# A change to a kernel

A Trainium2 kernel in raw Bass. Each change is traced through the code before it is run; then its result is given, and at the end why.

## The inputs

From the reference program:

~~~python
kernel_name = 'mk_conv_preact_d4_conv_nhwc768_r4_266d65'
~~~

The reference program's inputs, by name, type and shape:

~~~text
x: float32 [8, 32, 32, 192]
L0_conv_rope: float32 [1024, 32]
L0_conv_qkv_w: float32 [192, 576]
L0_conv_qkv_b: float32 [576]
L0_conv_proj_w: float32 [192, 192]
L0_conv_proj_b: float32 [192]
L1_conv_in_proj_w: float32 [192, 192]
L1_conv_conv_w: float32 [96, 1, 3, 3]
L1_conv_conv_b: float32 [96]
L1_conv_x_proj_w: float32 [4, 44, 96]
L1_conv_dt_projs_w: float32 [4, 96, 12]
L1_conv_dt_projs_b: float32 [4, 96]
L1_conv_A_logs: float32 [384, 16]
L1_conv_Ds: float32 [384]
L1_conv_out_norm_g: float32 [96]
L1_conv_out_norm_b: float32 [96]
L1_conv_out_proj_w: float32 [192, 96]
L2_conv_qkv_w: float32 [576, 192]
L2_conv_qkv_b: float32 [576]
L2_conv_proj_w: float32 [192, 192]
L2_conv_proj_b: float32 [192]
L2_conv_rel_pos_h: float32 [27, 16]
L2_conv_rel_pos_w: float32 [27, 16]
L3_conv_w_qkv: float32 [192, 576]
L3_conv_w_out: float32 [192, 192]
~~~

## The kernel

This version passes the check below. Parts that the changes do not touch are left out, as marked.

~~~python
from contextlib import ExitStack
import numpy as np
import concourse.bass as bass
from concourse import mybir
F32 = mybir.dt.float32
F32R = mybir.dt.float32r
BF16 = mybir.dt.bfloat16
ALU = mybir.AluOpType
ACT = mybir.ActivationFunctionType
AX = mybir.AxisListType
B, H, W, C = 8, 32, 32, 192
N = H * W
NH, HD = 12, 16
CP = 96
NC = C // CP
P = 128
NT = N // P
HF = 512
NHF = N // HF
NBUF = 4
HC = NH // NC
QR = 3 * HD
TWO = (2, 1)
THREE = (3, 2, 1)
BR = sum(THREE) * HD
DR = QR + 2 * W
VC = 32
MR, MB = 2, 3
GROUP = 6
A_LOG_MAX = 84.0
CONSTANTS = 41
KD, NS, R = 4, 16, 12
DB = P // NS
NG = CP // DB
FOLDS = 32 // DB
BANDS = CP // 32
HSS, HCS = 3, 6
WIN = 7
KROWS = 10
STORED = {"A": (16 * 6, 16 * 6), "C": (16 * 10, 16 * 6), "D": (16 * 4, 16 * 4)}
FIRST_STORED = {L: (q // 2, k // 2) for L, (q, k) in STORED.items()}
HEAD_IN = {"A": 16 * 2 * len(THREE), "C": 16 * (2 * len(THREE) + len(TWO)), "D": 16 * 2 * len(TWO)}
MAX_IN = {"A": 16 * MB, "C": 16 * MB, "D": 16 * MR}
OUT_IN = 16 * 2 * NHF
BACK_IN = 16 * HC
ROWS_IN = 16 * 2 * NBUF
BIG = -2.0 ** 100
FR = P // W
def constants():
# ... lines 50 to 82 left out
    c["lorows"] = lo
    return c
ATTN = ("A", "C", "D")
BIASED = ("A", "C")
class Space:
    pass
class NormSignals:
    def __init__(self, sem, L):
        self.stats = sem(f"{L}_stats")
        self.stat_sums = sem(f"{L}_stat_sums")
        self.var = sem(f"{L}_var")
        self.rstd = sem(f"{L}_rstd")
        self.xn = sem(f"{L}_xn")
class AttentionSignals(NormSignals):
    def __init__(self, sem, L):
        NormSignals.__init__(self, sem, L)
        self.qk_ps = sem(f"{L}_qk_ps")
        self.raw = sem(f"{L}_raw")
        if L == "A":
            self.rot_ps = sem(f"{L}_rot_ps")
        self.split = sem(f"{L}_split")
        self.v_ps = sem(f"{L}_v_ps")
        self.v_used = sem(f"{L}_v_used")
        self.s_ps = sem(f"{L}_s_ps")
        self.mx_used = sem(f"{L}_mx_used")
        self.mt = sem(f"{L}_mt")
        self.nm = sem(f"{L}_nm")
        self.nm_in = sem(f"{L}_nm_in")
        self.st_ps = sem(f"{L}_st_ps")
        self.pt = sem(f"{L}_pt")
        self.pt_used = sem(f"{L}_pt_used")
        self.oe = sem(f"{L}_oe")
        self.os = sem(f"{L}_os")
        self.o_in = sem(f"{L}_o_in")
        self.rdn = sem(f"{L}_rdn")
        self.rd_out = sem(f"{L}_rd_out")
        self.rb_in = sem(f"{L}_rb_in")
        self.oc = [sem(f"{L}_oc{i}") for i in range(NC)]
        self.proj_ps = sem(f"{L}_proj_ps")
        self.x_done = sem(f"{L}_x_done")
        if L == "C":
            self.rq_ps = sem(f"{L}_rq_ps")
            self.rq_hi = sem(f"{L}_rq_hi")
            self.rq = sem(f"{L}_rq")
        self.stored = [sem(f"{L}_stored{i}") for i in range(2)]
        self.heads = [sem(f"{L}_heads{i}") for i in range(2)]
class ScanSignals(NormSignals):
    def __init__(self, sem, L):
        NormSignals.__init__(self, sem, L)
        self.xz_ps = sem(f"{L}_xz_ps")
        self.xh = sem(f"{L}_xh")
        self.z_gate = sem(f"{L}_z_gate")
        self.z_used = sem(f"{L}_z_used")
        self.u_conv = sem(f"{L}_u_conv")
        self.u_gate = sem(f"{L}_u_gate")
        self.u = sem(f"{L}_u")
        self.dtp_ps = sem(f"{L}_dtp_ps")
        self.mag = sem(f"{L}_mag")
        self.relu = sem(f"{L}_relu")
        self.dtp_used = sem(f"{L}_dtp_used")
        self.ex = sem(f"{L}_ex")
        self.ex1 = sem(f"{L}_ex1")
        self.ln = sem(f"{L}_ln")
        self.soft = sem(f"{L}_soft")
        self.dt_hi = sem(f"{L}_dt_hi")
        self.du_hi = sem(f"{L}_du_hi")
        self.dt_lo = sem(f"{L}_dt_lo")
        self.du_lo = sem(f"{L}_du_lo")
        self.brep_ps = sem(f"{L}_brep_ps")
        self.brep = sem(f"{L}_brep")
        self.crep_ps = sem(f"{L}_crep_ps")
        self.crep = sem(f"{L}_crep")
        self.dt_ps = sem(f"{L}_dt_ps")
        self.da = sem(f"{L}_da")
        self.du_ps = sem(f"{L}_du_ps")
        self.bt = sem(f"{L}_bt")
        self.h = sem(f"{L}_h")
        self.hc = sem(f"{L}_hc")
        self.y = sem(f"{L}_y")
        self.ysb = sem(f"{L}_ysb")
        self.mean_ps = sem(f"{L}_mean_ps")
        self.sq = sem(f"{L}_sq")
        self.var_ps = sem(f"{L}_var_ps")
        self.rln = sem(f"{L}_rln")
        self.yz = sem(f"{L}_yz")
        self.out_ps = sem(f"{L}_out_ps")
def allocate(nc, ctx):
    m = Space()
    def sb(stack, name, shape, dt=F32):
        return stack.enter_context(nc.sbuf_tensor(name, shape, dt))
    def ps(name, shape):
        return ctx.enter_context(nc.psum_tensor(name, shape, F32))
    m.ring = ps("ring", [P, SLOTS, N])
    m.s1 = m.ring[:, 0, :].rearrange("p (a n) -> p a n", a=2)
    m.s2 = m.ring[:, 1:SLOTS, :]
    m.px = ps("px", [P, 2, HF])
    m.x = sb(ctx, "x", [CP, NC, N])
    m.xn = sb(ctx, "xn", [CP, NC, N])
    m.gn = sb(ctx, "gn", [CP, NC, 2, 6])
    m.mv = sb(ctx, "mv", [CP, NC, 2])
    m.gs = sb(ctx, "gs", [CP, NC, 2])
    m.gt = sb(ctx, "gt", [CP, NC])
    m.gv = sb(ctx, "gv", [CP, NC])
    m.gl = sb(ctx, "gl", [CP, NC])
    m.gr = sb(ctx, "gr", [CP, NC])
    m.eps = sb(ctx, "eps", [CP, 1])
    m.ident = sb(ctx, "ident", [P, P])
    m.group = sb(ctx, "group", [CP, CP])
    m.mean = sb(ctx, "mean", [CP, CP])
    m.rot = sb(ctx, "rot", [CP, CP])
    m.qb = [sb(ctx, f"qb{i}", [BR + MB, N], BF16) for i in range(NBUF)]
    m.kb = [sb(ctx, f"kb{i}", [BR + MB, N], BF16) for i in range(NBUF)]
    m.hot = sb(ctx, "hot", [P, N], F32R)
    m.vo = sb(ctx, "vo", [P, NT, NH, VC])
    m.w = {}
    for L in ATTN:
        m.w[L] = Space()
        m.w[L].qkv = sb(ctx, f"qkv_w{L}", [CP, NC, 3 * C])
        m.w[L].proj = sb(ctx, f"proj_w{L}", [CP, NC, C])
        if L in BIASED:
            m.w[L].qkb = sb(ctx, f"qk_b{L}", [CP, 4])
            m.w[L].vb = sb(ctx, f"v_b{L}", [P, 2, NH, HD])
            m.w[L].pb = sb(ctx, f"proj_b{L}", [CP, NC])
    m.relh = sb(ctx, "relh", [QR, H, H], F32R)
    m.relw = sb(ctx, "relw", [QR, W, W], F32R)
    m.inw = sb(ctx, "inw", [CP, NC, C])
    m.outw = sb(ctx, "outw", [CP, C])
    m.convw = sb(ctx, "convw", [CP, 9])
    m.convb = sb(ctx, "convb", [CP, 1])
    m.wdt = sb(ctx, "wdt", [CP, KD, CP])
    m.xbw = sb(ctx, "xbw", [CP, KD, P])
    m.xcw = sb(ctx, "xcw", [CP, KD, P])
    m.dtb = sb(ctx, "dtb", [CP, KD])
    m.arow = sb(ctx, "arow", [P, KD * NG])
    m.dskip = sb(ctx, "dskip", [CP, KD])
    m.diag = sb(ctx, "diag", [CP, CP])
    m.spread = sb(ctx, "spread", [CP, NG, P], F32R)
    m.fold = sb(ctx, "fold", [P, FOLDS, 32])
    m.lorows = sb(ctx, "lorows", [QR, 1])
    m.lng = sb(ctx, "lng", [CP, 1])
    m.lnb = sb(ctx, "lnb", [CP, 1])
    with ExitStack() as stage:
        m.hot_in = sb(stage, "hot_in", [P, N])
        m.far_in = sb(stage, "far_in", [DR - QR, N])
        m.near_in = sb(stage, "near_in", [DR - QR + MR, N])
        m.far_rows = sb(stage, "far_rows", [DR - QR, N], F32R)
        m.near_rows = sb(stage, "near_rows", [DR - QR + MR, N], F32R)
        m.spread_in = sb(stage, "spread_in", [CP, NG, P])
        m.xdtw = sb(stage, "xdtw", [R, KD, CP])
        m.dtw = sb(stage, "dtw", [R, KD, CP])
        m.rel_in = [sb(stage, f"rel_in{i}", [QR, H, H]) for i in range(2)]
    attn = ExitStack()
# ... lines 235 to 261 left out
    with ExitStack() as scan:
# ... lines 263 to 269 left out
        m.duh = [sb(scan, f"duh{i}", [CP, 2, N], F32R) for i in range(2)]
        m.brep = [sb(scan, f"brep{i}", [P, N]) for i in range(2)]
        m.crep = [sb(scan, f"crep{i}", [P, N]) for i in range(2)]
        m.hs = [sb(scan, f"hs{i}", [P, N]) for i in range(HSS)]
        m.hc = [sb(scan, f"hc{i}", [P, N]) for i in range(HCS)]
    m.qd = nc.dram_tensor("q_split", (2, C, N), F32, kind="Internal").ap()
    m.kd = nc.dram_tensor("k_split", (2, C, N), F32, kind="Internal").ap()
    m.qp = nc.dram_tensor("q_parts", (3, C, N), BF16, kind="Internal").ap()
    m.kp = nc.dram_tensor("k_parts", (3, C, N), BF16, kind="Internal").ap()
    m.far = nc.dram_tensor("far_rounded", (DR - QR, N), F32, kind="Internal").ap()
    m.near = nc.dram_tensor("near_rounded", (DR - QR + MR, N), F32, kind="Internal").ap()
    m.rd = nc.dram_tensor("reciprocals", (NC, NT * HC, P), F32, kind="Internal").ap()
    def sem(name):
        return ctx.enter_context(nc.semaphore(name))
# ... lines 284 to 296 left out
    m.s["B"] = ScanSignals(sem, "B")
    return m
def norm_vector(nc, dve, m, L, b):
    s = m.s[L]
# ... lines 301 to 306 left out
    nc.vector.drain()
    nc.vector.tensor_tensor(m.gt[:], m.mv[:, :, 0], m.mv[:, :, 0], ALU.mult)
    nc.vector.drain()
    nc.vector.tensor_tensor(m.mv[:, :, 1], m.mv[:, :, 1], m.gt[:], ALU.add).then_inc(s.stats, 1)
    dve.wait_ge(s.stat_sums, b + 1)
    nc.vector.tensor_copy(m.gs[:], m.px[0:CP, 1, 0:2 * NC].rearrange("p (c s) -> p c s", c=NC))
    nc.vector.drain()
    nc.vector.tensor_tensor(m.gt[:], m.gs[:, :, 0], m.gs[:, :, 0], ALU.mult)
    nc.vector.drain()
    nc.vector.tensor_tensor(m.gv[:], m.gs[:, :, 1], m.gt[:], ALU.subtract).then_inc(s.var, 1)
    dve.wait_ge(s.rstd, b + 1)
    for c in range(NC):
        nc.vector.tensor_scalar(m.xn[:, c, :], m.x[:, c, :], m.gs[:, c, 0:1], m.gr[:, c:c + 1],
                                ALU.subtract, ALU.mult).then_inc(s.xn, 1)
def norm_scalar(nc, act, m, L, b):
    s = m.s[L]
    act.wait_ge(s.var, b + 1)
    nc.scalar.activation(m.gl[:], m.gv[:], ACT.Ln, bias=m.eps[:, 0:1])
    nc.scalar.drain()
    nc.scalar.activation(m.gr[:], m.gl[:], ACT.Exp, scale=-0.5).then_inc(s.rstd, 1)
def norm_tensor(nc, pe, m, L, b):
    s = m.s[L]
    pe.wait_ge(s.stats, b + 1)
    nc.tensor.matmul(m.px[0:CP, 1, 0:2 * NC], m.group[:], m.mv[:].rearrange("p c s -> p (c s)"),
                     start=True, stop=True).then_inc(s.stat_sums, 1)
def flat(ps):
    return ps.rearrange("p a n -> p (a n)")
SLOTS = 3
STEPS = {"A": NT, "C": NT, "D": NT // 2}
UNITS = {L: NH * n for L, n in STEPS.items()}
LEAD = {"A": 13, "C": 13, "D": 8}
PTB = 4
JOBS = [(0, 0), (1, 0), (0, 1), (1, 1)]
def spans(L):
    if L == "D":
        keys = [(W * min(max(FR * t - WIN // 2, 0), H - KROWS), W * KROWS) for t in range(NT)]
        queries = [(P * min(max(t - 1, 0), NT - 3), 3 * P) for t in range(NT)]
    else:
        keys = queries = [(0, N)] * NT
    return keys, queries
def relatives(L, n):
    if L != "C":
        return []
    if n == 0:
        return [(0, 0), (0, 1)]
    h, left = divmod(n + 4, STEPS[L])
    return [(h, left)] if 0 < h < NH and left < 2 else []
def maxima_ready(L, n):
    return n % STEPS[L] == 0 and 0 < n <= UNITS[L]
def ring(L):
    units = []
    for n in range(UNITS[L] + LEAD[L]):
        for h, axis in relatives(L, n):
            units.append(("relative", h, axis))
        if n < UNITS[L]:
            units.append(("scores", n))
        if maxima_ready(L, n):
            units.append(("maxima", n // STEPS[L] - 1))
        if n >= LEAD[L]:
            units.append(("weights", n - LEAD[L]))
    return units
def slots(L):
    return {unit: i % SLOTS for i, unit in enumerate(ring(L))}
def by_image(ap, axis):
    return ap.rearrange("p (c r) -> p r c", r=H) if axis else ap.rearrange("p (r c) -> p r c", r=H)
def settle(eng, m):
    eng.sem_inc(m.settled, 1)
def attn_tensor(nc, pe, m, L, b):
# ... lines 375 to 379 left out
    for i, (which, c) in enumerate(JOBS):
# ... lines 381 to 389 left out
        if L == "A":
# ... lines 391 to 393 left out
            for f in range(NHF):
                last = nc.tensor.matmul(m.s1[0:CP, f, :], m.rot[:], m.raw[i % 2][:, f * HF:(f + 1) * HF],
                                        start=True, stop=True)
            last.then_inc(s.rot_ps, 1)
# ... lines 398 to 412 left out
    def claim(unit):
        i = place[unit]
        if i >= SLOTS:
# ... lines 416 to 422 left out
            else:
                pe.wait_ge(s.rq, 2 * (NH * b + old[1]) + old[2] + 1)
        return m.ring[:, i % SLOTS, :]
    def arrived(h):
        pe.wait_ge(s.heads[h % 2], HEAD_IN[L] * (NH // 2 * b + h // 2 + 1))
    def relative(h, axis):
        out = claim(("relative", h, axis))
        if axis == 0:
            arrived(h)
        settle(pe, m)
        table = (m.relh, m.relw)[axis]
        qs = m.qs[h % NBUF]
        for r in range(H):
            q = qs[0:QR, r:N:W] if axis else qs[0:QR, r * W:(r + 1) * W]
            last = nc.tensor.matmul(out[0:H, r * W:(r + 1) * W], table[:, r, :], q, start=True, stop=True)
        last.then_inc(s.rq_ps, 1)
# ... lines 439 to 460 left out
    def maxima(h):
        out = claim(("maxima", h))
        pe.wait_ge(s.mx_used, total * b + steps * (h + 1))
        nc.tensor.transpose(out[0:NT, 0:P], m.mx[h % 2][:], m.ident[:]).then_inc(s.mt, 1)
# ... lines 465 to 482 left out
    def seen_by(parity, f):
        return [t for t in range(parity, NT, 2) if queries[t][0] < (f + 1) * HF and sum(queries[t]) > f * HF]
    def values(h, i):
        unit = steps * h + (i if L == "D" else 2 * i + 1)
# ... lines 487 to 519 left out
    for kc in range(NC):
        pe.wait_ge(s.oc[kc], b + 1)
        for c in range(NC):
            for f in range(NHF):
                out = m.s1[0:CP, f, :] if c == 0 else m.s2[0:CP, 0, f * HF:(f + 1) * HF]
                last = nc.tensor.matmul(out, w.proj[:, kc, c * CP:(c + 1) * CP],
                                        m.ocm[:, kc, f * HF:(f + 1) * HF], start=kc == 0, stop=kc == NC - 1)
            if kc == NC - 1:
                last.then_inc(s.proj_ps, 1)
def attn_scalar(nc, act, m, L, b):
# ... lines 530 to 534 left out
    for i, (which, c) in enumerate(JOBS):
# ... lines 536 to 539 left out
        if L in BIASED:
            nc.scalar.activation(m.raw[i % 2][:], m.s2[0:CP, i % 2, :], ACT.Identity,
                                 bias=w.qkb[:, 2 * which + c:2 * which + c + 1], scale=scale).then_inc(s.raw, 1)
        else:
            nc.scalar.activation(m.raw[i % 2][:], m.s2[0:CP, i % 2, :], ACT.Copy).then_inc(s.raw, 1)
    if L == "C":
        for i in range(2):
            act.wait_ge(s.stored[i], STORED[L][i] * (b + 1))
    def relative(h, axis):
        act.wait_ge(s.rq_ps, 2 * (NH * b + h) + axis + 1)
        nc.scalar.activation(m.rq[h % NBUF][axis * H:(axis + 1) * H, :].rearrange("p (r c) -> p r c", r=H),
                             by_image(m.ring[0:H, slot[("relative", h, axis)], :], axis), ACT.Copy).then_inc(s.rq_hi, 1)
    def weights(g):
        act.wait_ge(s.st_ps, total * b + g + 1)
        if g >= PTB:
            act.wait_ge(s.pt_used, total * b + g - PTB + 1)
        ps, pt = m.ring[:, slot[("weights", g)], :], m.pt[g % PTB][:]
        if L == "D":
            nq = queries[0][1]
            ps = ps.rearrange("p (a n) -> p a n", a=2)[:, :, 0:nq]
            pt = pt[:, 0:2 * nq].rearrange("p (a n) -> p a n", a=2)
        nc.scalar.activation(pt, ps, ACT.Exp, scale=1.0 if L == "C" else HD ** -0.5).then_inc(s.pt, 1)
    def outputs(h):
        act.wait_ge(s.pt_used, total * b + steps * (h + 1))
        if h >= 2:
            act.wait_ge(s.os, NH * b + h - 1)
        nc.scalar.activation(m.oe[h % 2][:, 0, :], m.px[0:64, h % 2, :], ACT.Copy)
        nc.scalar.activation(m.oe[h % 2][:, 1, :], m.px[64:P, h % 2, :], ACT.Copy).then_inc(s.oe, 1)
    for n in range(total + lead):
        for h, axis in relatives(L, n):
# ... lines 570 to 576 left out
def attn_vector(nc, dve, m, L, b):
# ... lines 578 to 584 left out
    for i, (which, c) in enumerate(JOBS):
        dve.wait_ge(s.raw, 4 * b + i + 1)
        src = m.raw[i % 2]
        if L == "A":
            nc.vector.tensor_tensor(m.ra[:], src[:], m.cos[:], ALU.mult)
            dve.wait_ge(s.rot_ps, 4 * b + i + 1)
            nc.vector.tensor_tensor(m.rs[:], flat(m.s1[0:CP, :, :]), m.sin[:], ALU.mult)
            nc.vector.drain()
            nc.vector.tensor_tensor(src[:], m.ra[:], m.rs[:], ALU.add)
# ... lines 594 to 620 left out
    def relative(h, axis):
        dve.wait_ge(s.rq_hi, 2 * (NH * b + h) + axis + 1)
        rq = m.rq[h % NBUF]
        hi = rq[axis * H:(axis + 1) * H, :].bitcast(F32).rearrange("p (r c) -> p r c", r=H)
        lo = rq[(axis + 2) * H:(axis + 3) * H, :].rearrange("p (r c) -> p r c", r=H)
        nc.vector.tensor_tensor(lo, by_image(m.ring[0:H, slot[("relative", h, axis)], :], axis), hi,
                                ALU.subtract).then_inc(s.rq, 1)
    def scores(n):
        h, i = divmod(n, steps)
        dve.wait_ge(s.s_ps, total * b + n + 1)
        if i == 0 and h >= 2:
            dve.wait_ge(s.mt, NH * b + h - 1)
        ps = m.ring[:, slot[("scores", n)], :]
        if L == "D":
            out = m.mx[h % 2][:, 2 * i:2 * i + 2]
            ps = ps.rearrange("p (a n) -> p a n", a=2)[:, :, 0:keys[0][1]]
        else:
            out = m.mx[h % 2][:, i:i + 1]
        nc.vector.tensor_reduce(out, ps, AX.X, ALU.max).then_inc(s.mx_used, 1)
    def negated(h):
# ... lines 641 to 644 left out
        if L == "D":
            nc.vector.tensor_scalar(m.nm[:, 0, :], mt, -1.0, None, ALU.mult)
            nc.vector.drain()
            nc.vector.scalar_tensor_tensor(m.nm[:, 1, :], mt, -1.0, m.nm[:, 0, :].bitcast(F32),
                                           ALU.mult, ALU.subtract).then_inc(s.nm, 1)
        else:
            nc.vector.tensor_scalar(m.nb[:, 0, :], mt, -1.0, None, ALU.mult)
            nc.vector.drain()
            nc.vector.scalar_tensor_tensor(m.nr[:], mt, -1.0, m.nb[:, 0, :], ALU.mult, ALU.subtract)
            nc.vector.drain()
            nc.vector.tensor_copy(m.nb[:, 1, :], m.nr[:])
            nc.vector.drain()
            nc.vector.tensor_tensor(m.nb[:, 2, :], m.nr[:], m.nb[:, 1, :], ALU.subtract).then_inc(s.nm, 1)
    def reciprocals(c):
        dve.wait_ge(s.o_in, OUT_IN * (NH * b + HC * (c + 1)))
        nc.vector.reciprocal(m.rdn[c][:], m.dn[c][:]).then_inc(s.rdn, 1)
# ... lines 661 to 674 left out
    dve.wait_ge(s.rb_in, BACK_IN * (NC * b + NC))
    nc.vector.tensor_tensor(m.ocm[:, 1, :], m.ocm[:, 1, :], m.rb[:, 1, :], ALU.mult).then_inc(s.oc[1], 1)
    for c in range(NC):
        dve.wait_ge(s.proj_ps, NC * b + c + 1)
        psum = flat(m.s1[0:CP, :, :]) if c == 0 else m.s2[0:CP, 0, :]
        if L in BIASED:
            nc.vector.scalar_tensor_tensor(m.x[:, c, :], psum, w.pb[:, c:c + 1], m.x[:, c, :],
# ... lines 682 to 684 left out
    nc.vector.drain()
def attn_pool(nc, pool, m, L, b):
    s = m.s[L]
    for h in range(NH):
        pool.wait_ge(s.oe, NH * b + h + 1)
        if h >= 2:
            pool.wait_ge(s.o_in, OUT_IN * (NH * b + h - 1))
        nc.gpsimd.tensor_tensor(m.os[h % 2][:], m.oe[h % 2][:, 0, :], m.oe[h % 2][:, 1, :],
                                ALU.add).then_inc(s.os, 1)
        if h == NH - 2:
            pool.wait_ge(s.rb_in, BACK_IN * (NC * b + 1))
            nc.gpsimd.tensor_tensor(m.ocm[:, 0, :], m.ocm[:, 0, :], m.rb[:, 0, :], ALU.mult).then_inc(s.oc[0], 1)
def attn_sync(nc, sp, m, L, b):
    s = m.s[L]
    steps, total = STEPS[L], UNITS[L]
    def split(i, which, c):
        sp.wait_ge(s.split, 4 * b + i + 1)
        rows = slice(c * CP, (c + 1) * CP)
        if L == "D" or (L == "C" and which == 0):
            for part, src in enumerate((m.hi, m.lo)):
                sp.dma_start((m.qd, m.kd)[which][part, rows, :], src[i % 2][:].bitcast(F32)) \
                    .then_inc(s.stored[i % 2], 16)
        if L != "D":
            for part in range(3):
                sp.dma_start((m.qp, m.kp)[which][part, rows, :], m.part[i % 2][:, part, :]) \
                    .then_inc(s.stored[i % 2], 16)
# ... lines 711 to 722 left out
                if side == "q":
                    parts = src[0:n, row:row + HD, :]
                else:
                    parts = src[part:part + 1, row:row + HD, :].broadcast_to([n, HD, N])
                if src in (m.qd, m.kd):
                    to = to.bitcast(F32)
                sp.dma_start(to, parts).then_inc(s.heads[h % 2], 16)
                r += n
    def maxima(h):
        sp.wait_ge(s.nm, NH * b + h + 1)
        u = h % NBUF
        for r in range(MR if L == "D" else MB):
            if L == "D":
                dst, src = m.qs[u][DR + r:DR + r + 1, :].bitcast(F32), m.nm[:, r, :].bitcast(F32)
            else:
                dst, src = m.qb[u][BR + r:BR + r + 1, :], m.nb[:, r, :]
            sp.dma_start(dst.rearrange("r (t n) -> r t n", t=NT), src).then_inc(s.nm_in, 16)
    def store(h):
        sp.wait_ge(s.os, NH * b + h + 1)
        if h >= 1:
            settle(sp, m)
            sp.wait_ge(s.o_in, OUT_IN * (NH * b + h))
        c, i = divmod(h, HC)
        for f in range(NHF):
            o = m.os[h % 2][32 * f:32 * f + HD, :]
            sp.dma_start(m.ocm[HD * i:HD * (i + 1), c, f * HF:(f + 1) * HF], o).then_inc(s.o_in, 16)
            total_row = m.os[h % 2][32 * f + HD:32 * f + HD + 1, :].rearrange("r (t n) -> r t n", t=NT // 2)
            rows = slice(NT * i + NT // 2 * f, NT * i + NT // 2 * (f + 1))
            sp.dma_start(m.dn[c][rows, :], total_row).then_inc(s.o_in, 16)
    def back(c):
        sp.wait_ge(s.rdn, NC * b + c + 1)
        sp.dma_start(m.rd[c], m.rdn[c][:]).then_inc(s.rd_out, 16)
    def spread(c):
        sp.wait_ge(s.rd_out, 16 * (NC * b + c + 1))
        if c == 1:
            settle(sp, m)
            sp.wait_ge(s.rb_in, BACK_IN * (NC * b + 1))
        for i in range(HC):
            src = m.rd[c:c + 1, NT * i:NT * (i + 1), :].rearrange("c t n -> c (t n)").broadcast_to([HD, N])
            sp.dma_start(m.rb[HD * i:HD * (i + 1), c, :], src).then_inc(s.rb_in, 16)
    for i in range(2):
        split(i, *JOBS[i])
    for i in range(2):
        sp.wait_ge(s.stored[i], STORED[L][i] * b + FIRST_STORED[L][i])
    load(0)
    for i in range(2, 4):
        split(i, *JOBS[i])
    load(1)
    for h in (2, 3):
        sp.wait_ge(s.heads[h % 2], HEAD_IN[L] * (NH // 2 * b + 1))
        load(h)
    for i in range(2):
        sp.wait_ge(s.stored[i], STORED[L][i] * (b + 1))
    maxima(0)
    for h in range(NH):
        if h + 1 < NH:
            maxima(h + 1)
        if h >= 1:
            store(h - 1)
        if h == NH - 3:
            back(0)
        if h == NH - 2:
            spread(0)
        if L == "C" and 2 <= h < 2 + NBUF:
            sp.dma_start(m.qs[h - 2][QR:DR, :].bitcast(F32), m.far).then_inc(m.rows_in, 16)
            sp.dma_start(m.ks[h - 2][QR:DR + MR, :].bitcast(F32), m.near).then_inc(m.rows_in, 16)
        if h + NBUF < NH:
            sp.wait_ge(s.st_ps, total * b + steps * (h + 1))
            load(h + NBUF)
    store(NH - 1)
    back(1)
    spread(1)
TILES = KD * NG
PER = NG // BANDS
ORDER = [PER * band + v for v in range(PER) for band in range(BANDS)]
def scan_order(ap, k):
    return ap[:, ::-1] if k >= 2 else ap
def steps_of(ap, k, f0, f1):
    if k % 2 == 0:
        return scan_order(ap, k)[:, f0 * HF:f1 * HF]
    columns = ap.rearrange("p (h w) -> p w h", h=H)
    if k >= 2:
        columns = columns[:, ::-1, ::-1]
    return columns[:, f0 * W // 2:f1 * W // 2, :]
def scan_tensor(nc, pe, m, b):
    s = m.s["B"]
    norm_tensor(nc, pe, m, "B", b)
    pe.wait_ge(s.xn, NC * b + NC)
    for o in range(2):
        for f in range(NHF):
            for kc in range(NC):
                last = nc.tensor.matmul(m.s2[0:CP, o, f * HF:(f + 1) * HF], m.inw[:, kc, o * CP:(o + 1) * CP],
                                        m.xn[:, kc, f * HF:(f + 1) * HF], start=kc == 0, stop=kc == NC - 1)
        last.then_inc(s.xz_ps, 1)
    pe.wait_ge(s.u, b + 1)
    for f in range(NHF):
        nc.tensor.matmul(m.px[0:CP, f, :], m.diag[:], m.u[:, f * HF:(f + 1) * HF],
                         start=True, stop=False, skip_group_check=True)
    def project(k, wt, rows, f, ready):
        nc.tensor.matmul(m.s1[0:rows, f, :], wt[:, k, :], steps_of(m.u[:], k, f, f + 1),
                         start=True, stop=True).then_inc(ready, 1)
    def spread_dt(i):
        k, j = divmod(i, NG)
        if j == 0:
            pe.wait_ge(s.dt_lo, KD * b + k + 1)
        if i == 1:
            pe.wait_ge(s.z_used, b + 1)
        if i >= 2:
            pe.wait_ge(s.h, TILES * b + i - 1)
        for f in range(NHF):
            for part in range(2):
                last = nc.tensor.matmul(m.s2[:, i % 2, f * HF:(f + 1) * HF], m.spread[:, ORDER[j], :],
                                        m.dth[k % 2][:, part, f * HF:(f + 1) * HF], start=part == 0, stop=part == 1)
        last.then_inc(s.dt_ps, 1)
    def spread_du(i, halves):
        k, j = divmod(i, NG)
        if j == 0:
            pe.wait_ge(s.du_lo, KD * b + k + 1)
        for f in halves:
            for part in range(2):
                last = nc.tensor.matmul(m.s1[:, f, :], m.spread[:, ORDER[j], :],
                                        m.duh[k % 2][:, part, f * HF:(f + 1) * HF], start=part == 0, stop=part == 1)
            last.then_inc(s.du_ps, 1)
    def fold(i, f):
        pe.wait_ge(s.hc, TILES * b + i + 1)
        for t in range(i - BANDS + 1, i + 1):
            k, j = divmod(t, NG)
            v, band = divmod(j, BANDS)
            hc = scan_order(m.hc[t % HCS], k)
            if k % 2 == 0:
                rhs = hc[:, f * HF:(f + 1) * HF]
            else:
                rhs = hc.rearrange("p (w h) -> p h w", h=H)[:, f * H // 2:(f + 1) * H // 2, :]
            last = nc.tensor.matmul(m.px[32 * band:32 * (band + 1), f, :], m.fold[:, v, :], rhs, start=False,
                                    stop=t >= TILES - BANDS, skip_group_check=True)
        last.then_inc(s.y, 1)
    for f in range(NHF):
        project(0, m.wdt, CP, f, s.dtp_ps)
    pe.wait_ge(s.dtp_used, NHF * KD * b + NHF)
    for f in range(NHF):
        project(0, m.xbw, P, f, s.brep_ps)
    pe.wait_ge(s.brep, NHF * KD * b + NHF)
    for f in range(NHF):
        project(0, m.xcw, P, f, s.crep_ps)
    pe.wait_ge(s.crep, NHF * KD * b + NHF)
    spread_du(0, (0, 1))
    for i in range(TILES):
        k, j = divmod(i, NG)
        spread_dt(i)
        pe.wait_ge(s.bt, TILES * b + i + 1)
        f, ahead = j % 2, NHF * (KD * b + k + 1) + j % 2 + 1
        if k + 1 < KD and j < 2:
# ... lines 875 to 878 left out
        elif k + 1 < KD and j < 4:
            project(k + 1, m.xbw, P, f, s.brep_ps)
            spread_du(i + 1, (1 - f,))
            pe.wait_ge(s.brep, ahead)
            spread_du(i + 1, (f,))
        elif k + 1 < KD and j < 6:
# ... lines 885 to 887 left out
            spread_du(i + 1, (f,))
        elif i + 1 < TILES:
            spread_du(i + 1, (0, 1))
        if i > BANDS and i % BANDS == 1:
# ... lines 892 to 894 left out
    for f in range(NHF):
        fold(TILES - 1, f)
    pe.wait_ge(s.ysb, b + 1)
    for f in range(NHF):
        last = nc.tensor.matmul(m.s1[0:CP, f, :], m.mean[:], m.t0[:, f * HF:(f + 1) * HF], start=True, stop=True)
    last.then_inc(s.mean_ps, 1)
    pe.wait_ge(s.sq, b + 1)
    for f in range(NHF):
        last = nc.tensor.matmul(m.s2[0:CP, 0, f * HF:(f + 1) * HF], m.mean[:], m.dt[:, f * HF:(f + 1) * HF],
                                start=True, stop=True)
    last.then_inc(s.var_ps, 1)
    pe.wait_ge(s.yz, b + 1)
    for c in range(NC):
        for f in range(NHF):
            out = m.s1[0:CP, f, :] if c == 0 else m.s2[0:CP, 1, f * HF:(f + 1) * HF]
            last = nc.tensor.matmul(out, m.outw[:, c * CP:(c + 1) * CP], m.du[:, f * HF:(f + 1) * HF],
                                    start=True, stop=True)
        last.then_inc(s.out_ps, 1)
def scan_scalar(nc, act, m, b):
    s = m.s["B"]
    norm_scalar(nc, act, m, "B", b)
    act.wait_ge(s.xz_ps, 2 * b + 1)
    nc.scalar.activation(m.pad[:, 1:H + 1, 1:W + 1], m.s2[0:CP, 0, :].rearrange("p (h w) -> p h w", h=H),
                         ACT.Copy).then_inc(s.xh, 1)
    act.wait_ge(s.xz_ps, 2 * b + 2)
    nc.scalar.activation(m.zs[:], m.s2[0:CP, 1, :], ACT.Sigmoid).then_inc(s.z_gate, 1)
    act.wait_ge(s.u_conv, b + 1)
    nc.scalar.activation(m.t1[:], m.t0[:], ACT.Sigmoid).then_inc(s.u_gate, 1)
    nc.scalar.preload_act_table_set("natural_log_exp_and_others")
    def raw_dt(k, f):
        act.wait_ge(s.dtp_ps, NHF * (KD * b + k) + f + 1)
        nc.scalar.activation(m.dt[:, f * HF:(f + 1) * HF], m.s1[0:CP, f, :], ACT.Identity,
                             bias=m.dtb[:, k:k + 1]).then_inc(s.dtp_used, 1)
    def magnitude(k):
        act.wait_ge(s.dtp_used, NHF * (KD * b + k) + 2)
        nc.scalar.activation(m.t1[:], m.dt[:], ACT.Abs).then_inc(s.mag, 1)
        nc.scalar.activation(m.dt[:], m.dt[:], ACT.Relu).then_inc(s.relu, 1)
    def exponent(k):
        turn = KD * b + k
        act.wait_ge(s.mag, turn + 1)
        nc.scalar.activation(m.t1[:], m.t1[:], ACT.Exp, scale=-1.0).then_inc(s.ex, 1)
        act.wait_ge(s.ex, turn + 1)
        nc.scalar.activation(m.t0[:], m.t1[:], ACT.Copy, bias=1.0).then_inc(s.ex1, 1)
    def logarithm(k):
        turn = KD * b + k
        act.wait_ge(s.ex1, turn + 1)
        nc.scalar.activation(m.du[:], m.t0[:], ACT.Ln).then_inc(s.ln, 1)
    def copy_b(k, f):
        act.wait_ge(s.brep_ps, NHF * (KD * b + k) + f + 1)
        nc.scalar.activation(m.brep[k % 2][:, f * HF:(f + 1) * HF], m.s1[:, f, :], ACT.Copy).then_inc(s.brep, 1)
    def copy_c(k, f):
        act.wait_ge(s.crep_ps, NHF * (KD * b + k) + f + 1)
        nc.scalar.activation(m.crep[k % 2][:, f * HF:(f + 1) * HF], m.s1[:, f, :], ACT.Copy).then_inc(s.crep, 1)
    def high_dt(k):
        act.wait_ge(s.soft, 2 * (KD * b + k) + 1)
        nc.scalar.activation(m.dth[k % 2][:, 0, :], m.dt[:], ACT.Copy).then_inc(s.dt_hi, 1)
    def high_du(k):
        act.wait_ge(s.soft, 2 * (KD * b + k) + 2)
        nc.scalar.activation(m.duh[k % 2][:, 0, :], m.du[:], ACT.Copy).then_inc(s.du_hi, 1)
    for f in range(NHF):
        raw_dt(0, f)
    magnitude(0)
    exponent(0)
    logarithm(0)
    for f in range(NHF):
        copy_b(0, f)
    high_dt(0)
    for f in range(NHF):
        copy_c(0, f)
    high_du(0)
    for i in range(TILES):
        k, j = divmod(i, NG)
        act.wait_ge(s.dt_ps, TILES * b + i + 1)
        g = NG * k + ORDER[j]
        nc.scalar.activation(m.s2[:, i % 2, :], m.s2[:, i % 2, :], ACT.Exp,
                             scale=m.arow[:, g:g + 1]).then_inc(s.da, 1)
        if k + 1 < KD and j < 2:
            raw_dt(k + 1, j)
        elif k + 1 < KD and j < 4:
            copy_b(k + 1, j - 2)
        elif k + 1 < KD and j < 6:
            copy_c(k + 1, j - 4)
        if k + 1 < KD and j == 2:
            magnitude(k + 1)
        if k + 1 < KD and j == 3:
            exponent(k + 1)
        if k + 1 < KD and j == 4:
            logarithm(k + 1)
        if k + 1 < KD and j == 8:
            high_dt(k + 1)
        if k + 1 < KD and j == 9:
            high_du(k + 1)
    act.wait_ge(s.var_ps, b + 1)
    nc.scalar.activation(m.t0[:], m.s2[0:CP, 0, :], ACT.Ln, bias=m.eps[:, 0:1])
    nc.scalar.drain()
    nc.scalar.activation(m.t0[:], m.t0[:], ACT.Exp, scale=-0.5).then_inc(s.rln, 1)
def scan_vector(nc, dve, m, b):
    s = m.s["B"]
    norm_vector(nc, dve, m, "B", b)
    s1 = flat(m.s1[0:CP, :, :])
    nc.vector.memset(m.pad[:, 0, :], 0.0)
    nc.vector.memset(m.pad[:, H + 1, :], 0.0)
    nc.vector.memset(m.pad[:, 1:H + 1, 0:1], 0.0)
    nc.vector.memset(m.pad[:, 1:H + 1, W + 1:W + 2], 0.0)
    nc.vector.drain()
    dve.wait_ge(s.xh, b + 1)
    acc = m.t0[:].rearrange("p (h w) -> p h w", h=H)
    nc.vector.tensor_scalar(acc, m.pad[:, 0:H, 0:W], m.convw[:, 0:1], m.convb[:, 0:1], ALU.mult, ALU.add)
    for a in range(1, 9):
        nc.vector.drain()
        last = nc.vector.scalar_tensor_tensor(acc, m.pad[:, a // 3:a // 3 + H, a % 3:a % 3 + W],
                                              m.convw[:, a:a + 1], acc, ALU.mult, ALU.add)
    last.then_inc(s.u_conv, 1)
    dve.wait_ge(s.z_gate, b + 1)
    nc.vector.tensor_tensor(m.zs[:], m.s2[0:CP, 1, :], m.zs[:], ALU.mult).then_inc(s.z_used, 1)
    dve.wait_ge(s.u_gate, b + 1)
    nc.vector.tensor_tensor(m.u[:], m.t0[:], m.t1[:], ALU.mult).then_inc(s.u, 1)
    def correct(k):
        dve.wait_ge(s.ln, KD * b + k + 1)
        dve.wait_ge(s.relu, KD * b + k + 1)
        nc.vector.scalar_tensor_tensor(m.t0[:], m.t0[:], 1.0, m.t1[:], ALU.subtract, ALU.subtract)
    def tail(k):
        nc.vector.drain()
        nc.vector.tensor_tensor(m.du[:], m.du[:], m.t0[:], ALU.subtract)
    def floor(k):
        nc.vector.drain()
        nc.vector.scalar_tensor_tensor(m.du[:], m.t1[:], 0.5, m.du[:], ALU.mult, ALU.max)
    def softplus(k):
        nc.vector.drain()
        nc.vector.tensor_tensor(m.dt[:], m.dt[:], m.du[:], ALU.add).then_inc(s.soft, 1)
    def scaled(k):
        nc.vector.drain()
        du, dt = m.du, m.dt
        if k % 2:
            du, dt = du.rearrange("p (w h) -> p w h", h=H), dt.rearrange("p (w h) -> p w h", h=H)
        nc.vector.tensor_tensor(du, dt, steps_of(m.u[:], k, 0, 2), ALU.mult).then_inc(s.soft, 1)
    def low_dt(k):
        dve.wait_ge(s.dt_hi, KD * b + k + 1)
        nc.vector.tensor_tensor(m.dth[k % 2][:, 1, :], m.dt[:], m.dth[k % 2][:, 0, :].bitcast(F32), ALU.subtract) \
            .then_inc(s.dt_lo, 1)
    def low_du(k):
        dve.wait_ge(s.du_hi, KD * b + k + 1)
        nc.vector.tensor_tensor(m.duh[k % 2][:, 1, :], m.du[:], m.duh[k % 2][:, 0, :].bitcast(F32), ALU.subtract) \
            .then_inc(s.du_lo, 1)
    def input_term(i):
        k = i // NG
        if i % NG == 0:
            dve.wait_ge(s.brep, NHF * (KD * b + k + 1))
        dve.wait_ge(s.du_ps, NHF * (TILES * b + i + 1))
        if i >= HSS:
            dve.wait_ge(s.hc, TILES * b + i - HSS + 1)
        nc.vector.tensor_tensor(m.hs[i % HSS][:], flat(m.s1[:]), m.brep[k % 2][:], ALU.mult).then_inc(s.bt, 1)
    for step in (correct, tail, floor, softplus, scaled, low_dt, low_du):
        step(0)
    input_term(0)
    for i in range(TILES):
        k, j = divmod(i, NG)
        if i + 1 < TILES:
            input_term(i + 1)
        dve.wait_ge(s.bt, TILES * b + i + 1)
        dve.wait_ge(s.da, TILES * b + i + 1)
        nc.vector.tensor_tensor_scan(m.hs[i % HSS][:], m.s2[:, i % 2, :], m.hs[i % HSS][:], 0.0,
                                     ALU.mult, ALU.add).then_inc(s.h, 1)
        if k + 1 < KD and j == 5:
            correct(k + 1)
        if k + 1 < KD and j == 6:
            tail(k + 1)
        if k + 1 < KD and j == 7:
            floor(k + 1)
        if k + 1 < KD and j == 8:
            softplus(k + 1)
            scaled(k + 1)
        if k + 1 < KD and j == 9:
            low_dt(k + 1)
        if k + 1 < KD and j == 10:
            low_du(k + 1)
    dve.wait_ge(s.y, NHF * (TILES // BANDS * (b + 1)))
    nc.vector.tensor_copy(m.t0[:], flat(m.px[0:CP, :, :])).then_inc(s.ysb, 1)
    nc.vector.drain()
    dve.wait_ge(s.mean_ps, b + 1)
    nc.vector.tensor_tensor(m.t1[:], m.t0[:], s1, ALU.subtract)
    nc.vector.drain()
    nc.vector.tensor_tensor(m.dt[:], m.t1[:], m.t1[:], ALU.mult).then_inc(s.sq, 1)
    dve.wait_ge(s.rln, b + 1)
    nc.vector.tensor_tensor(m.t1[:], m.t1[:], m.t0[:], ALU.mult)
    nc.vector.drain()
    nc.vector.tensor_scalar(m.t1[:], m.t1[:], m.lng[:, 0:1], m.lnb[:, 0:1], ALU.mult, ALU.add)
    nc.vector.drain()
    nc.vector.tensor_tensor(m.du[:], m.t1[:], m.zs[:], ALU.mult).then_inc(s.yz, 1)
    for c in range(NC):
        dve.wait_ge(s.out_ps, NC * b + c + 1)
        psum = s1 if c == 0 else m.s2[0:CP, 1, :]
        nc.vector.tensor_tensor(m.x[:, c, :], psum, m.x[:, c, :], ALU.add)
    nc.vector.drain()
def scan_pool(nc, pool, m, b):
    s = m.s["B"]
    for i in range(TILES):
        k, j = divmod(i, NG)
        if j == 0:
            pool.wait_ge(s.crep, NHF * (KD * b + k + 1))
        pool.wait_ge(s.h, TILES * b + i + 1)
        if i >= HCS:
            pool.wait_ge(s.y, NHF * (TILES // BANDS * b + (i - HCS) // BANDS + 1))
        nc.gpsimd.tensor_tensor(m.hc[i % HCS][:], m.hs[i % HSS][:], m.crep[k % 2][:], ALU.mult).then_inc(s.hc, 1)
def build(nc, d, out):
    ctx = ExitStack()
    nc.disable_value_cache = True
    with ctx:
        m = allocate(nc, ctx)
        block = ctx.enter_context(nc.Block())
        @block.sync
        def _(sp):
            loads = [(m.ident[:], d["ident"]), (m.group[:], d["group"]), (m.mean[:], d["mean"]),
                     (m.rot[:], d["rot"]),
                     (m.hot_in[:], d["onehot"]), (m.far_in[:], d["far"]), (m.near_in[:], d["near"]),
                     (m.lorows[:], d["lorows"]), (m.fold[:], d["fold"]),
                     (m.spread_in[:], d["spread"]),
                     (m.inw[:], d["in_w"]), (m.outw[:], d["out_w"]), (m.convw[:], d["conv_w"]),
                     (m.convb[:], d["conv_b"]), (m.xdtw[:], d["xdt_w"]), (m.xbw[:], d["xb_w"]),
                     (m.xcw[:], d["xc_w"]), (m.dtw[:], d["dt_w"]), (m.dtb[:], d["dt_b"]),
                     (m.arow[:], d["a_log"]), (m.dskip[:], d["d_skip"]), (m.lng[:], d["ln_g"]),
                     (m.lnb[:], d["ln_b"])]
            for L in ATTN:
                loads += [(m.w[L].qkv[:], d[f"qkv_w{L}"]), (m.w[L].proj[:], d[f"proj_w{L}"])]
                if L in BIASED:
                    vb = d[f"qkv_b{L}"]
                    loads += [(m.w[L].qkb[:], d[f"qk_b{L}"]), (m.w[L].pb[:], d[f"proj_b{L}"]),
                              (m.w[L].vb[:].rearrange("p a h d -> p a (h d)"),
                               bass.AP(vb.tensor, 2 * C, [[0, P], [0, 2], [1, C]]))]
            for i in range(2):
                loads += [(m.rel_in[i][r * HD:(r + 1) * HD], d[("rel_h", "rel_w")[i]]) for r in range(3)]
            for dst, src in loads:
                sp.dma_start(dst, src).then_inc(m.const_in, 16)
            assert len(loads) == CONSTANTS
            sp.wait_ge(m.rounded, 2)
            sp.dma_start(m.far, m.far_rows[:].bitcast(F32)).then_inc(m.rows_out, 16)
            sp.dma_start(m.near, m.near_rows[:].bitcast(F32)).then_inc(m.rows_out, 16)
            sp.wait_ge(m.const_ready, 1)
            sp.wait_ge(m.rows_out, 32)
            with sp.Fori(0, B) as b:
                sp.dma_start(m.x[:], d["x"][bass.ds(b, 1)].rearrange("a c p n -> p (a c) n")) \
                    .then_inc(m.x_in, 16)
                sp.dma_start(m.cos[:], d["cos"]).then_inc(m.rope_in, 16)
                sp.dma_start(m.sin[:], d["sin"]).then_inc(m.rope_in, 16)
                for L in ATTN:
                    attn_sync(nc, sp, m, L, b)
                sp.wait_ge(m.s["D"].x_done, NC * b + NC)
                sp.dma_start(out[bass.ds(b, 1)].rearrange("a c p n -> p (a c) n"), m.x[:]) \
                    .then_inc(m.out_done, 16)
                sp.wait_ge(m.out_done, 16 * b + 16)
                settle(sp, m)
        @block.vector
        def _(dve):
            nc.vector.memset(m.eps[:], 1e-5)
            nc.vector.memset(m.vo[:, :, :, HD:VC], 1.0)
            for u in range(NBUF):
                nc.vector.memset(m.kb[u][BR:BR + MB, :], 1.0)
            dve.wait_ge(m.const_in, 16 * CONSTANTS)
            nc.vector.tensor_scalar(m.arow[:], m.arow[:], A_LOG_MAX, None, ALU.min).then_inc(m.a_log, 1)
            nc.vector.tensor_copy(m.hot[:], m.hot_in[:])
            nc.vector.tensor_copy(m.far_rows[:], m.far_in[:]).then_inc(m.rounded, 1)
            nc.vector.tensor_copy(m.near_rows[:], m.near_in[:]).then_inc(m.rounded, 1)
            nc.vector.tensor_copy(m.spread[:], m.spread_in[:])
            dve.wait_ge(m.wdt_ps, 1)
            nc.vector.tensor_copy(m.wdt[:], m.px[0:CP, 0, 0:KD * CP].rearrange("p (k c) -> p k c", k=KD))
            nc.vector.tensor_scalar(m.w["C"].qkb[:, 2:4], m.w["C"].qkb[:, 2:4], HD ** -0.5, None, ALU.mult)
            nc.vector.tensor_reduce(m.gt[:, 0:1], m.dskip[:], AX.X, ALU.add)
            nc.vector.drain()
            nc.vector.tensor_scalar(m.diag[:], m.ident[0:CP, 0:CP], m.gt[:, 0:1], None, ALU.mult)
            dve.wait_ge(m.a_exp, 1)
            nc.vector.tensor_scalar(m.arow[:], m.arow[:], -1.0, None, ALU.mult)
            for i, rel in enumerate((m.relh, m.relw)):
                v = m.rel_in[i][:]
                nc.vector.tensor_copy(rel[:], v)
                nc.vector.drain()
                nc.vector.scalar_tensor_tensor(rel[:], rel[:].bitcast(F32), m.lorows[:, 0:1], v,
                                               ALU.mult, ALU.add)
            nc.vector.drain().then_inc(m.const_ready, 1)
            with dve.Fori(0, B) as b:
# ... lines 1174 to 1179 left out
        def _(act):
            nc.scalar.preload_act_table_set("natural_log_exp_and_others")
            act.wait_ge(m.a_log, 1)
            nc.scalar.activation(m.arow[:], m.arow[:], ACT.Exp).then_inc(m.a_exp, 1)
            act.wait_ge(m.const_ready, 1)
            with act.Fori(0, B) as b:
                attn_scalar(nc, act, m, "A", b)
                scan_scalar(nc, act, m, b)
                attn_scalar(nc, act, m, "C", b)
                attn_scalar(nc, act, m, "D", b)
        @block.tensor
        def _(pe):
            pe.wait_ge(m.const_in, 16 * CONSTANTS)
            for k in range(KD):
                last = nc.tensor.matmul(m.px[0:CP, 0, k * CP:(k + 1) * CP], m.xdtw[:, k, :], m.dtw[:, k, :],
                                        start=True, stop=True)
            last.then_inc(m.wdt_ps, 1)
            pe.wait_ge(m.const_ready, 1)
            with pe.Fori(0, B) as b:
                attn_tensor(nc, pe, m, "A", b)
                scan_tensor(nc, pe, m, b)
                attn_tensor(nc, pe, m, "C", b)
                attn_tensor(nc, pe, m, "D", b)
        @block.gpsimd
        def _(pool):
            pool.wait_ge(m.const_ready, 1)
            with pool.Fori(0, B) as b:
                attn_pool(nc, pool, m, "A", b)
                scan_pool(nc, pool, m, b)
                attn_pool(nc, pool, m, "C", b)
                attn_pool(nc, pool, m, "D", b)
def chunks(a):
    return a.reshape(NC, CP, -1).transpose(1, 0, 2)
def layout(i):
    d = dict(constants())
    d["x"] = i["x"].reshape(B, N, NC, CP).transpose(0, 2, 3, 1)
    rope = i["L0_conv_rope"].reshape(N, 2, HD).transpose(1, 2, 0)
    d["sin"], d["cos"] = np.tile(rope[0], (CP // HD, 1)), np.tile(rope[1], (CP // HD, 1))
# ... lines 1218 to 1220 left out
    for L, n in (("A", "L0"), ("C", "L2")):
# ... lines 1222 to 1235 left out
    d["xb_w"] = np.tile(xp[:, :, R:R + NS], (1, 1, DB))
    d["xc_w"] = np.tile(xp[:, :, R + NS:R + 2 * NS], (1, 1, DB))
# ... lines 1238 to 1242 left out
    d["ln_b"] = i["L1_conv_out_norm_b"].reshape(CP, 1)
    return {k: np.ascontiguousarray(v) for k, v in d.items()}
def kernel(**inputs):
    import concourse.bacc as bacc
    from concourse.bass_utils import run_bass_kernel_spmd as run
    arrays = layout({k: np.asarray(v) for k, v in inputs.items()})
    nc = bacc.Bacc("TRN2", target_bir_lowering=False, num_devices=1)
    d = {k: nc.dram_tensor(f"in_{k}", a.shape, mybir.dt.from_np(a.dtype), kind="ExternalInput").ap()
         for k, a in arrays.items()}
    out = nc.dram_tensor("out", (B, NC, CP, N), F32, kind="ExternalOutput").ap()
    build(nc, d, out)
    r = run(nc, [{f"in_{k}": a for k, a in arrays.items()}], core_ids=[0])
    return r.results[0]["out"].transpose(0, 3, 1, 2).reshape(B, H, W, C)
~~~

## The check

Each version is built for the chip and then run in the instruction-level simulator with its race detector on. The run must end, and the outputs must be finite and agree with the reference within bounds. A version can fail by a data race, a semaphore race, a deadlock, NaN or inf, wrong values, a read of memory that it has not written, or a refusal by the build. The simulator fills memory that was never written with NaN and refuses most reads of bytes that still belong to an earlier tile. The race detector takes semaphore waits and drains, with what follows from them, as order. Queue order serves between TensorE's matmuls and transposes, except in the row-tile case below; on another engine it does not order a compute instruction's write after an earlier compute instruction's read, whatever the distance. It also counts as data races, when nothing orders them, two engines on one PSUM bank and 32-partition quadrant, reads included; two matmuls from different row tiles of one tiling mode into one bank and quadrant; and two Pool instructions in which different Q7 cores both read or both write the same 16 partitions, the cores being counted from each operand's start partition. A wait on an engine's compute instruction covers its earlier compute instructions. Most reads of SBUF or PSUM bytes last written under another tensor's name are refused, padding included.

## Change 1, to the kernel above

~~~diff
--- before.py
+++ after.py
@@ -156,6 +156,7 @@
         self.da = sem(f"{L}_da")
         self.du_ps = sem(f"{L}_du_ps")
         self.bt = sem(f"{L}_bt")
+        self.bt_pool = sem(f"{L}_bt_pool")
         self.h = sem(f"{L}_h")
         self.hc = sem(f"{L}_hc")
         self.y = sem(f"{L}_y")
@@ -795,6 +796,8 @@
 TILES = KD * NG
 PER = NG // BANDS
 ORDER = [PER * band + v for v in range(PER) for band in range(BANDS)]
+def by_pool(i):
+    return i % HSS == HSS - 1
 def scan_order(ap, k):
     return ap[:, ::-1] if k >= 2 else ap
 def steps_of(ap, k, f0, f1):
@@ -968,6 +971,11 @@
         g = NG * k + ORDER[j]
         nc.scalar.activation(m.s2[:, i % 2, :], m.s2[:, i % 2, :], ACT.Exp,
                              scale=m.arow[:, g:g + 1]).then_inc(s.da, 1)
+        if i + 1 < TILES and by_pool(i + 1):
+            act.wait_ge(s.du_ps, NHF * (TILES * b + i + 2))
+            if i + 1 >= HSS:
+                act.wait_ge(s.hc, TILES * b + i + 2 - HSS)
+            nc.scalar.activation(m.hs[(i + 1) % HSS][:], flat(m.s1[:]), ACT.Copy).then_inc(s.bt, 1)
         if k + 1 < KD and j < 2:
             raw_dt(k + 1, j)
         elif k + 1 < KD and j < 4:
@@ -1049,9 +1057,11 @@
     input_term(0)
     for i in range(TILES):
         k, j = divmod(i, NG)
-        if i + 1 < TILES:
+        if i + 1 < TILES and not by_pool(i + 1):
             input_term(i + 1)
         dve.wait_ge(s.bt, TILES * b + i + 1)
+        if by_pool(i):
+            dve.wait_ge(s.bt_pool, TILES // HSS * b + i // HSS + 1)
         dve.wait_ge(s.da, TILES * b + i + 1)
         nc.vector.tensor_tensor_scan(m.hs[i % HSS][:], m.s2[:, i % 2, :], m.hs[i % HSS][:], 0.0,
                                      ALU.mult, ALU.add).then_inc(s.h, 1)
@@ -1090,6 +1100,12 @@
     s = m.s["B"]
     for i in range(TILES):
         k, j = divmod(i, NG)
+        if i + 1 < TILES and by_pool(i + 1):
+            if j == 1:
+                pool.wait_ge(s.brep, NHF * (KD * b + k + 1))
+            pool.wait_ge(s.bt, TILES * b + i + 2)
+            nc.gpsimd.tensor_tensor(m.hs[(i + 1) % HSS][:], m.hs[(i + 1) % HSS][:], m.brep[k % 2][:],
+                                    ALU.mult).then_inc(s.bt_pool, 1)
         if j == 0:
             pool.wait_ge(s.crep, NHF * (KD * b + k + 1))
         pool.wait_ge(s.h, TILES * b + i + 1)
~~~

### Trace

1. The diff, hunk by hunk.
 - `ScanSignals`: one new semaphore, `bt_pool`.
 - `by_pool(i)`: true where `i % HSS == HSS - 1`.
 - `scan_scalar`: after the exponential of tile i, when i+1 is a pool tile, ACT waits on `du_ps` (and on `hc` from tile 3), copies `flat(m.s1[:])` to `m.hs[(i + 1) % HSS]` and increments `bt`. This sits in front of `raw_dt`/`copy_b`/`copy_c`.
 - `scan_vector`: `input_term(i + 1)` is skipped for pool tiles, and the scan of a pool tile waits on `bt_pool` as well.
 - `scan_pool`: before `hc` of tile i, Pool multiplies `m.hs[(i + 1) % HSS]` by `m.brep[k % 2]` in place and increments `bt_pool`.

2. Constants. P=128 and NS=16 give DB=8. CP=96 gives NG=12, and KD=4 gives TILES=48. BANDS=3, HSS=3, HCS=6, NHF=2. Pool tiles are 2, 5, 8, ..., 47, which is 16 per image, and `TILES // HSS` is 16. NG is a multiple of 3, so the iterations i that carry the new ACT block have j in {1, 4, 7, 10}, and tile i+1 is always in the same k as i.

3. `bt_pool`. Only Pool increments it, once per pool tile. The wait `TILES // HSS * b + i // HSS + 1` gives 1 at i=2, 2 at i=5 and 16 at i=47; the next image starts at 17. The count agrees.

4. `bt` now has two incrementers, DVE and ACT. Can an increment come out of turn?
 - ACT's increment for tile 2 follows `act.wait_ge(s.du_ps, NHF * (TILES * b + i + 2))`, which at i=1, b=0 is 6.
 - The tile-2 `du_ps` increments come from PE iteration 1, after `pe.wait_ge(s.bt, TILES * b + i + 1)` with value 2. So DVE's increments for tiles 0 and 1 precede it.
 - DVE's tile 3 waits for `du_ps` 8, which comes from PE iteration 2 after `bt` 3, hence after ACT's increment.
 The increments are chained in tile order, so each `bt` value has one meaning. No semaphore race here.

5. Operand legality. The ACT copy reads PSUM `s1` (128 partitions, 1024 fp32) and writes SBUF fp32 `hs`. Pool reads `hs` and `brep`, both SBUF, and writes SBUF. The Trainium skill's PSUM page bars GpSimd from PSUM, and Pool touches none. All three Pool operands start at partition 0, so each core works on its own 16 partitions. `m.hs` is written by the ACT copy before Pool reads it, through `pool.wait_ge(s.bt, TILES * b + i + 2)`.

6. `hs` reuse. ACT's overwrite of slot 2 at i=4 (tile 5) waits for `hc` ≥ 4+2-3 = 3, meaning that Pool has read tile 2's `hs`. That wait also covers DVE's scan of tile 2, since `hc` of tile 2 waits for `h` ≥ 3. Closed by `act.wait_ge(s.hc, TILES * b + i + 2 - HSS)`.

7. `brep` read by Pool: at j=1 there is a wait on `NHF * (KD * b + k + 1)`, both halves of this k. The buffer alternates by k, and the rewrite two k later lies behind scans that wait on `bt_pool`. No fault seen.

8. Does ACT's new wait need something that PE produces only after later ACT work? The wait at i=1 is for `du_ps` ≥ 6: both halves of tile 2. It is in front of `raw_dt(k + 1, j)` in ACT's in-order queue. PE's order in iteration i has to be set against it.

9. PE at j < 6 with k+1 < KD does a projection into half f of `s1` alongside the spread of tile i+1. The printed branch j < 4 shows the pattern:
 - `project(k + 1, m.xbw, P, f, s.brep_ps)`
 - `spread_du(i + 1, (1 - f,))`
 - `pe.wait_ge(s.brep, ahead)`
 - `spread_du(i + 1, (f,))`
 Half f of `s1` first holds the projection, is drained by ACT, and only then receives the second half of `du`. The body of the j < 2 branch (four lines) and the start of the j < 6 branch (three lines) are left out; the latter's last line, `spread_du(i + 1, (f,))`, is printed.

10. Which branch does the new ACT block meet? From step 2, j is 1, 4, 7 or 10, so j=2 and j=3 (the fully printed branch) never carry it. At j=7 and 10, PE takes `elif i + 1 < TILES: spread_du(i + 1, (0, 1))` with no ACT dependence, which is safe. At j=1 and j=4 the left-out lines matter.

11. What can be established for j=1 and j=4 from printed lines?
 - `project` writes `m.s1[0:rows, f, :]`. `raw_dt` and `copy_c` read `m.s1[0:CP, f, :]` and `m.s1[:, f, :]`. `spread_du` with half f writes the same bank with `start=part == 0`, which overwrites.
 - At j=4, f=0, and the printed last call is `spread_du(i + 1, (f,))`. A projection issued in the left-out lines ahead of it into half 0 must have been read by `copy_c` before that call, or its values are lost. `ahead` is computed for exactly such a wait: at i=4, `NHF * (0 + 0 + 1) + 0 + 1` = 3, the third `crep`.
 - At j=1, `ahead` is 2 + 1 + 1 = 4, the fourth `dtp_used`, made by `raw_dt(1, 1)`.
 The two readers are printed in `scan_scalar`, in iteration j=1 and j=4, after the new block.

12. Hand run at b=0.
 - i=0: tile 1 is not a pool tile. PE projects half 0 and ACT runs `raw_dt(1, 0)`, so `dtp_used` = 3. Tile 1 is spread, and `du_ps` = 4. DVE's `input_term(1)` brings `bt` to 2.
 - i=1: PE runs `spread_dt(1)`, passes `bt` ≥ 2, projects half f=1 and spreads half 0 of tile 2, so `du_ps` = 5. It then needs `dtp_used` = 4 before it may spread half 1.
 - ACT at i=1: the exponential runs on `dt_ps` 2, then the new wait for `du_ps` ≥ 6 holds. `raw_dt(1, 1)`, the only source of the fourth `dtp_used`, is behind it.
 PE waits for ACT's `raw_dt`; ACT waits for PE's second half. Neither can move. Before the change the `du_ps` wait was on DVE, so ACT was free to drain the projection.

13. Could another order in the left-out lines avoid this? To satisfy ACT, both halves of tile 2 must be in `s1` when it copies, while the projection that ACT reads afterwards in the same bank must have been issued before `spread_du` of half f. Overwriting an undrained projection would already spoil `dt` in the passing kernel. Putting the projection after both spreads would contradict the printed sibling and the j < 6 tail. The cycle stands, and recurs at i=4 on `crep`.

14. The remaining waits after i=1: DVE stops at `bt` ≥ 3 for tile 2, and Pool stops at `bt` ≥ 3 before `hc` of tile 1. Both are consequences of the same cycle and do not break it.

15. Weighing: semaphore order, slot reuse and operand rules hold in steps 3 to 7. The first thing met is the cycle between ACT's `du_ps` wait and PE's `dtp_used` wait in iteration 1 of the first image, on every schedule. The exact wait line in the j < 2 branch is left out, but the bank sharing forces it. Forecast: a deadlock.

Verdict before the run: it deadlocks (chance of passing: 4 in 100).

### Result

The version deadlocked.

~~~text
DeadlockException: Deadlock detected!
simulate(): machine quiescent with 11 timeline(s) still parked — deadlock:
  Core 0: ACT waits for PE, PE waits for ACT.
  The program has branches, so an instruction said to be still to come may never run.
  Core 0: ACT is stuck at I-7253 (Activation, kernel.py:978): B_du_ps (Sem242) is 5 and must be >= 6. PE I-12504 (Matmult, kernel.py:846) adds 1 on each pass of its loop, and PE is stuck in that loop at I-12559; 95 more instructions would add to it.
  Core 0: PE is stuck at I-12559 (Matmult, kernel.py:846): B_dtp_used (Sem227) is 3 and must be >= 4. ACT I-7140 (Activation, kernel.py:929) adds 1 on each pass of its loop, and ACT is stuck in that loop at I-7253; 7 more instructions would add to it.
  Core 0: PL is stuck at I-19210 (TensorTensor, kernel.py:1107): B_bt (Sem243) is 2 and must be >= 3. ACT I-7253 (Activation, kernel.py:978) would add 1, but ACT is stuck at it; 47 more instructions would add to it.
  Core 0: DVE is stuck at I-20577 (FusedRegOps, just before kernel.py:1054): B_du_ps (Sem242) is 5 and must be >= 8. PE I-12504 (Matmult, kernel.py:846) adds 1 on each pa
~~~

## Trying a fix

Step 12 found this cycle: ACT holds at B_du_ps 5, needing 6, and PE at B_dtp_used 3, needing 4. The repair must drain the projection before ACT waits for both halves. Moving the copy behind `raw_dt` and `copy_c` also cures the twin at j=4.

~~~diff
--- before.py
+++ after.py
@@ -972,9 +972,4 @@
         nc.scalar.activation(m.s2[:, i % 2, :], m.s2[:, i % 2, :], ACT.Exp,
                              scale=m.arow[:, g:g + 1]).then_inc(s.da, 1)
-        if i + 1 < TILES and by_pool(i + 1):
-            act.wait_ge(s.du_ps, NHF * (TILES * b + i + 2))
-            if i + 1 >= HSS:
-                act.wait_ge(s.hc, TILES * b + i + 2 - HSS)
-            nc.scalar.activation(m.hs[(i + 1) % HSS][:], flat(m.s1[:]), ACT.Copy).then_inc(s.bt, 1)
         if k + 1 < KD and j < 2:
             raw_dt(k + 1, j)
@@ -983,4 +978,9 @@
         elif k + 1 < KD and j < 6:
             copy_c(k + 1, j - 4)
+        if i + 1 < TILES and by_pool(i + 1):
+            act.wait_ge(s.du_ps, NHF * (TILES * b + i + 2))
+            if i + 1 >= HSS:
+                act.wait_ge(s.hc, TILES * b + i + 2 - HSS)
+            nc.scalar.activation(m.hs[(i + 1) % HSS][:], flat(m.s1[:]), ACT.Copy).then_inc(s.bt, 1)
         if k + 1 < KD and j == 2:
             magnitude(k + 1)
~~~

`raw_dt(k + 1, 1)` or `copy_c(k + 1, 0)` now runs first, so PE can spread the second half and ACT's wait is met. The counts of `bt`, `hc` and `bt_pool` stay the same. At j=4 the copy precedes `logarithm(k + 1)`, whose reader `correct(k + 1)` comes only at j=5. The remaining risk is a left-out line, or an order that DVE's former `bt` increments supplied and that the deadlock hid; the printed waits on `h` and `hc` appear to cover it. Chance of passing: 88 in 100.

The patched version passed the check.

The run confirms that the moved block ends the deadlock, with no race or wrong value in the simulator; the patched version was not run on a chip. It cures the fault and keeps Pool's multiply. The copy for a pool tile now follows the drain at j=1 and j=4.

The cycle at j=4 rests on left-out lines and was not run alone. "whose reader `correct(k + 1)`" is false: `correct` waits on `s.ln` but reads `m.t0` and `m.t1`; `tail`, at j=6, reads `m.du`.

## Why change 1 failed

In an in-order queue, a wait must not stand ahead of the work that lets it be met. This comes from the code and from the Trainium skill's TensorE page, which calls ScalarE's queue strict FIFO, so a chip would hang too (not run).

In the passing kernel the wait on `du_ps` stood in DVE's `input_term`, so ACT stayed free to drain the projection from the bank.

The trace in hindsight. The forecast of a deadlock was right, and step 12 decided it. Step 14 has a false statement, "DVE stops at `bt` ≥ 3 for tile 2": in iteration 2 `input_term(i + 1)` stands before the next `bt` wait, and DVE is stuck there on `B_du_ps`, 5 against 8. Pool's stop at `bt` ≥ 3 is as stated. Steps 9, 11, 12 and 13 inferred PE's wait in the j < 2 branch from its printed sibling; the message confirms that wait. The recurrence at i=4 on `crep` was not reached in the failing version. The patched version's pass supports steps 3 to 7 on counts, slots and operands in the simulator.

To carry over. When a wait moves to another engine, check whether the awaited producer itself needs something from that engine, and whether the new wait stands ahead of that work in its queue. Here that work was the drain of another value from the same PSUM bank.
